# Six output buffers for the expert-product pipeline, and a reordered hand-over from the last attention batch to the routed products

A Trainium2 kernel in raw Bass, reviewed for correctness before it was run.

## The reference

~~~python
import numpy as np
import jax
import jax.numpy as jnp
def _softmax(x, axis=-1):
    return jax.nn.softmax(x, axis=axis)
def _gelu(x):
    return jax.nn.gelu(x, approximate=True)
def _silu(x):
    return jax.nn.silu(x)
def _sigmoid(x):
    return jax.nn.sigmoid(x)
def _layernorm(x, axis=-1, eps=1e-05):
    m = jnp.mean(x, axis=axis, keepdims=True)
    v = jnp.var(x, axis=axis, keepdims=True)
    return (x - m) / jnp.sqrt(v + eps)
def _scatter_add(tgt, idx, src, axis=0):
    return tgt.at[idx].add(src)
def _segment_sum(src, seg, n):
    return jax.ops.segment_sum(src, seg, n)
kernel_name = 'mk_decoder_preln_d1_seqx_r4_3c2e36'
def setup_inputs(seed: int=0):
    np.random.seed(seed)
    _w = jnp.asarray
    def _rec_inputs():
        import jax
        import jax.numpy as jnp
        _rk = jax.random.key(seed)
        x = -0.0005207 + 1.001 * jax.random.normal(jax.random.fold_in(_rk, 1), (8, 256, 512), jnp.float32)
        _lenS = 256 - jax.random.randint(jax.random.fold_in(_rk, 7), (8,), 0, max(1, 256 // 4) + 1, jnp.int32)
        _lenS2 = 256 - jax.random.randint(jax.random.fold_in(_rk, 8), (8,), 0, max(1, 256 // 4) + 1, jnp.int32)
        _ctx_2048P = jax.random.normal(jax.random.fold_in(_rk, 12), (8, 16, 512), jnp.float32)
        _ctx_2048c = jax.random.dirichlet(jax.random.fold_in(_rk, 512), 0.3 * jnp.ones((16,), jnp.float32), (8, 256))
        _ctx_2048t = jnp.einsum('bsk,bkd->bsd', _ctx_2048c, _ctx_2048P)
        _ctx_2048t = _ctx_2048t * jax.lax.rsqrt(jnp.mean(jnp.square(_ctx_2048t)) + 1e-12) * 0.953939
        ctx_2048 = -5.72187e-05 + 0.999849 * (_ctx_2048t + 0.3 * jax.random.normal(jax.random.fold_in(_rk, 612), (8, 256, 512), jnp.float32))
        _validS = jnp.arange(256)[None, :] < _lenS[:, None]
        _validS2 = jnp.arange(256)[None, :] < _lenS2[:, None]
        _causal = jnp.tril(jnp.ones((256, 256), dtype=bool))
        mask_BxSx4224_bf0 = jnp.logical_not(jnp.ones((8, 256, 1056), dtype=bool))
        return (x, ctx_2048, mask_BxSx4224_bf0)
    x, ctx_2048, mask_BxSx4224_bf0 = _rec_inputs()
    def _L0_attn_setup():
        import jax, jax.numpy as jnp
        import numpy as np
        HIDDEN = 512
        HEADS = 16
        HEAD_DIM = HIDDEN // HEADS
        NEG = -10000000000.0
        key = jax.random.key(seed)
        k1, k2, k3 = jax.random.split(key, 3)
        x = jax.random.normal(k1, (2, 512, HIDDEN), dtype=jnp.float32)
        w_qkv = jax.random.normal(k2, (HIDDEN, 3 * HIDDEN), dtype=jnp.float32) / np.sqrt(HIDDEN)
        w_out = jax.random.normal(k3, (HIDDEN, HIDDEN), dtype=jnp.float32) / np.sqrt(HIDDEN)
        return {'x': x, 'w_qkv': w_qkv, 'w_out': w_out}
    _L0_attn_all = _L0_attn_setup()
    _L0_attn_in = {k: v for k, v in _L0_attn_all.items() if k in ('w_qkv', 'w_out')}
    del _L0_attn_all
    def _L0_xattn_setup():
        import jax, jax.numpy as jnp
        import numpy as np
        import math
        DIM = 512
        B, Q_LEN, KV_LEN = (8, 128, 1024)
        key = jax.random.key(seed)
        ks = jax.random.split(key, 8)
        x = jax.random.normal(ks[0], (B, Q_LEN, DIM), dtype=jnp.float32)
        mask = jnp.zeros((B, Q_LEN, KV_LEN + Q_LEN), dtype=bool)
        k_cache = jax.random.normal(ks[1], (B, KV_LEN, DIM), dtype=jnp.float32)
        v_cache = jax.random.normal(ks[2], (B, KV_LEN, DIM), dtype=jnp.float32)
        scale = 1.0 / math.sqrt(DIM)
        wq = jax.random.normal(ks[3], (DIM, DIM), dtype=jnp.float32) * scale
        wk = jax.random.normal(ks[4], (DIM, DIM), dtype=jnp.float32) * scale
        wv = jax.random.normal(ks[5], (DIM, DIM), dtype=jnp.float32) * scale
        wo = jax.random.normal(ks[6], (DIM, DIM), dtype=jnp.float32) * scale
        return {'x': x, 'mask': mask, 'k_cache': k_cache, 'v_cache': v_cache, 'wq': wq, 'wk': wk, 'wv': wv, 'wo': wo}
    _L0_xattn_all = _L0_xattn_setup()
    _L0_xattn_in = {k: v for k, v in _L0_xattn_all.items() if k in ('wq', 'wk', 'wv', 'wo')}
    del _L0_xattn_all
    def _L0_ffn_setup():
        import jax, jax.numpy as jnp
        import numpy as np
        B, S, H, E = (4, 512, 512, 8)
        key = jax.random.key(seed)
        k_x, k_wg, k_w, k_b = jax.random.split(key, 4)
        x = jax.random.normal(k_x, (B, S, H), dtype=jnp.float32)
        wg = jax.random.normal(k_wg, (H, E), dtype=jnp.float32) * (1.0 / np.sqrt(H))
        W = jax.random.normal(k_w, (E, H, H), dtype=jnp.float32) * (1.0 / np.sqrt(H))
        b = jax.random.normal(k_b, (E, H), dtype=jnp.float32) * 0.01
        return {'x': x, 'wg': wg, 'W': W, 'b': b}
    _L0_ffn_all = _L0_ffn_setup()
    _L0_ffn_in = {k: v for k, v in _L0_ffn_all.items() if k in ('wg', 'W', 'b')}
    del _L0_ffn_all
    return {'x': x, 'ctx_2048': ctx_2048, 'mask_BxSx4224_bf0': mask_BxSx4224_bf0, 'L0_attn_w_qkv': _L0_attn_in['w_qkv'], 'L0_attn_w_out': _L0_attn_in['w_out'], 'L0_xattn_wq': _L0_xattn_in['wq'], 'L0_xattn_wk': _L0_xattn_in['wk'], 'L0_xattn_wv': _L0_xattn_in['wv'], 'L0_xattn_wo': _L0_xattn_in['wo'], 'L0_ffn_wg': _L0_ffn_in['wg'], 'L0_ffn_W': _L0_ffn_in['W'], 'L0_ffn_b': _L0_ffn_in['b']}
def reference(x, ctx_2048, mask_BxSx4224_bf0, L0_attn_w_qkv, L0_attn_w_out, L0_xattn_wq, L0_xattn_wk, L0_xattn_wv, L0_xattn_wo, L0_ffn_wg, L0_ffn_W, L0_ffn_b):
    import jax
    import jax.numpy as jnp
    def _L0_attn_ref(x, w_qkv, w_out):
        import jax, jax.numpy as jnp
        import numpy as np
        HIDDEN = 512
        HEADS = 16
        HEAD_DIM = HIDDEN // HEADS
        NEG = -10000000000.0
        b, s, _ = x.shape
        qkv = x @ w_qkv
        qkv = qkv.reshape(b, s, 3, HEADS, HEAD_DIM)
        q, k, v = (qkv[:, :, 0], qkv[:, :, 1], qkv[:, :, 2])
        scale = jnp.sqrt(jnp.float32(HEAD_DIM)).astype(x.dtype)
        q = q / scale
        scores = jnp.einsum('bqhd,bkhd->bhqk', q, k)
        causal_mask = jnp.arange(s)[:, None] >= jnp.arange(s)[None, :]
        scores = jnp.where(causal_mask[None, None], scores, NEG)
        attn = jax.nn.softmax(scores, axis=-1)
        out = jnp.einsum('bhqk,bkhd->bqhd', attn, v).reshape(b, s, HIDDEN)
        return out @ w_out
    def _L0_xattn_ref(x, mask, k_cache, v_cache, wq, wk, wv, wo):
        import jax, jax.numpy as jnp
        import numpy as np
        import math
        DIM = 512
        B, Q_LEN, KV_LEN = (8, 128, 1024)
        q = jnp.einsum('bsd,ed->bse', x, wq)
        k_new = jnp.einsum('bsd,ed->bse', x, wk)
        v_new = jnp.einsum('bsd,ed->bse', x, wv)
        k = jnp.concatenate([k_cache, k_new], axis=1)
        v = jnp.concatenate([v_cache, v_new], axis=1)
        scale = 1.0 / math.sqrt(q.shape[-1])
        scores = jnp.einsum('bqd,bkd->bqk', q, k) * scale
        attn = jax.nn.softmax(scores, axis=-1)
        out = jnp.einsum('bqk,bkd->bqd', attn, v)
        return jnp.einsum('bqd,ed->bqe', out, wo)
    def _L0_ffn_ref(x, wg, W, b):
        import jax, jax.numpy as jnp
        import numpy as np
        B, S, H, E = (4, 512, 512, 8)
        Bv, Sv, Hv = x.shape
        Ev = W.shape[0]
        xt = x.reshape(-1, Hv)
        logits = xt @ wg
        probs = jax.nn.softmax(logits, axis=-1)
        idx = jnp.argmax(probs, axis=-1)
        gate = jnp.take_along_axis(probs, idx[:, None], axis=1)
        onehot = jax.nn.one_hot(idx, Ev, dtype=x.dtype)
        expert_out = jnp.einsum('nh,eoh->neo', xt, W) + b[None, :, :]
        combine = onehot * gate
        out = jnp.einsum('ne,neo->no', combine, expert_out)
        return out.reshape(Bv, Sv, Hv)
    x = x + _L0_attn_ref(_layernorm(x, axis=-1), L0_attn_w_qkv, L0_attn_w_out)
    x = x + _L0_xattn_ref(_layernorm(x, axis=-1), mask_BxSx4224_bf0, ctx_2048, ctx_2048, L0_xattn_wq, L0_xattn_wk, L0_xattn_wv, L0_xattn_wo)
    x = x + _L0_ffn_ref(_layernorm(x, axis=-1), L0_ffn_wg, L0_ffn_W, L0_ffn_b)
    return x
_drawn_inputs = setup_inputs
def setup_inputs(seed=0):
    import zlib
    import numpy as np
    out = dict(_drawn_inputs(seed))
    spreads = {}
    factors = {'L0_ffn_b': 8.0}
    for name, (base, spread) in spreads.items():
        noise = np.random.default_rng([zlib.crc32(name.encode()), seed]).standard_normal(out[name].shape)
        drawn = base * np.exp(spread * noise) if base else spread * noise
        out[name] = jnp.asarray(drawn.astype(out[name].dtype))
    for name, factor in factors.items():
        out[name] = (out[name] * factor).astype(out[name].dtype)
    return out
~~~

## The kernel before

This version passed the check below.

Parts that the change does not touch are left out, as marked.

~~~python
import math
from contextlib import ExitStack
import concourse.bass as bass
from concourse import mybir
F32 = mybir.dt.float32
F32R = mybir.dt.float32r
BF16 = mybir.dt.bfloat16
F16 = mybir.dt.float16
I32 = mybir.dt.int32
U32 = mybir.dt.uint32
ALU = mybir.AluOpType
ACT = mybir.ActivationFunctionType
AX = mybir.AxisListType
P = 128
B, S, D = 8, 256, 512
DC = D // P
TB = S // P
NT = B * TB
H, HD = 16, 32
HG = P // HD
G = H // HG
E = 8
STAGED = 3
CONTEXTS = 2
EPS = 1e-5
NEG = -1e10
BIG = 3e38
# ... lines 28 to 45 left out
CROSS_PLACES = {"q": 0, "k": 1, "v": 2, "o": 7}
# ... lines 47 to 51 left out
def self_attention(nc, ident, x, w_qkv, w_out, x1, xin, xr, xn, x1_out, x1_last_out, stage, stage_in, next_weights,
                   ctx, ctx_t, experts):
    scale = float(HD) ** -0.5
    LN_UNIT = 15.0 * math.log(2.0)
    NPROB, NPT = HG, 2 * HG
    with ExitStack() as cx:
        sb = lambda n, s, d=F32: cx.enter_context(nc.sbuf_tensor(n, s, d))
        ps = lambda n, s: cx.enter_context(nc.psum_tensor(n, s, F32))
        sem = lambda n: cx.enter_context(nc.semaphore(n))
# ... lines 61 to 101 left out
        SLOTS = {0: ["q2"], 1: ["k2"], 2: ["q3"], 3: ["k3"], 4: ["u0"], 5: ["u1"], 6: ["w0"], 7: ["w1"], 8: ["X0", "X1"],
                 10: ["y0"], 11: ["y1"], 12: ["q0"], 13: ["k0"], 14: ["q1"], 15: ["k1"]}
        NEXT, LATE = ("X0", "X1", "q0", "k0", "q1", "k1"), ("y0", "y1")
        ORDER = [j for s in sorted(SLOTS) for j in SLOTS[s]]
        PROLOGUE = [j for j in ORDER if j in NEXT]
        JOBS, HI_JOBS = len(ORDER), len(ORDER) - len(LATE)
        BANK = {j: i % 3 if i < JOBS - 1 else 1 for i, j in enumerate(ORDER)}
        HI_LAG, LO_LAG, DMA_LAG, RINV_LAG, WIDE_LAG, AV_LAG, R_LAG, ON_LAG, OT_HI_LAG, OT_LAG = 1, 2, 2, 2, 3, 7, 7, 8, 9, 10
        LO_JOB_LAG, PARTS_LAG = 1, {"u": 2, "w": 4}
        PASSES = ((0, 0), (1, 0), (0, 1), (1, 1), (2, 0))
        PIECES = ("q0", "k0", "q1", "k1", "q2", "k2", "q3", "k3")
        SPLIT_FIRST = {"X0": ["q0"], "X1": ["k0"], "q0": ["q1"], "k0": ["k1"], "q1": ["q2"], "k1": ["k2"]}
        SPLIT_LATER = {0: ["q3"], 1: ["k3"]}
        WO_LATER = {8: 0, 9: 1, 12: 2, 13: 3}
        CROSS = {(B - 1, "q0"): "q0", (B - 1, "k0"): "q1", (B - 1, "q1"): "q2", (B - 1, "k1"): "q3", (B, "q2"): "k0",
                 (B, "k2"): "k1", (B, "q3"): "k2", (B, "k3"): "k3", (B, "u0"): "v0", (B, "u1"): "v1"}
        NEXT_PIECES = {**{(B - 2, 2 * i + 1): i for i in range(2 * DC)}, **{(B - 1, 2 * i + 5): 2 * DC + i for i in range(DC)}}
        CTX_SLOTS = {(B, 0): 0, (B, 1): 1}
# ... lines 120 to 198 left out
        V_JOBS = ("u0", "u1", "w0", "w1")
# ... lines 200 to 281 left out
        def _(pool):
# ... lines 283 to 315 left out
            def slot(n, h):
# ... lines 317 to 322 left out
                if t is not None:
# ... lines 324 to 326 left out
                    pool.sem_inc(tick_pool, 1)
                    nc.gpsimd.tensor_copy(p_part[:, t % NPROB, 0, :], prob[:, t % NPROB, :]).then_inc(p_hi_done, 1)
                g = group_at(h, WIDE_LAG, n)
                if g is not None:
# ... lines 331 to 365 left out
        CONSTS = 5
        @block.scalar
        def _(act):
# ... lines 369 to 395 left out
            def slot(n, h):
# ... lines 397 to 405 left out
                if g is not None:
                    if g == 0 and not (isinstance(n, int) and n < 1):
                        act.wait_ge(job_done, job_at("y1", n) + 1)
                    act.wait_ge(on_done, groups_before(h, OT_HI_LAG, n) + 1)
                    nc.scalar.copy(ot_hi[:, g, :], o_sb[g % 2][:]).then_inc(ot_hi_done, 1)
# ... lines 411 to 440 left out
        def _(pe):
# ... lines 442 to 503 left out
            def values(g, h, n):
                before, of = groups_before(h, AV_LAG, n), n if h >= AV_LAG else n - 1
                first_use = {0: "u1", G // 2: "w1"}.get(g)
                if first_use:
                    pe.wait_ge(v_mid_done, v_at(first_use, of) + 1)
                wait(pe, on_done, before)
                for j in range(HG):
# ... lines 511 to 513 left out
                for a, z in PASSES:
                    if first_use and a == 2:
                        pe.wait_ge(v_done, v_at(first_use, of) + 1)
                    for k, seen, blocks in ((0, slice(0, S), slice(0, 2)), (1, slice(P, S), slice(2, 3))):
                        for j in range(HG):
# ... lines 519 to 552 left out
        def _(dve):
# ... lines 554 to 561 left out
            def norm_sums(k):
# ... lines 563 to 566 left out
                dve.wait_ge(ln_dve, k * 5 + 4)
                nc.vector.tensor_scalar(veps[:], mv[:, :, 1], EPS, None, ALU.add).then_inc(ln_dve, 1)
            def norm_apply(k, t):
                dve.wait_ge(ln_rstd, k + 1)
# ... lines 571 to 576 left out
            def evac(j, n):
                if j in LATE:
                    dve.wait_ge(job_done, job_at(j, n) + 1)
                    dve.wait_ge(xr_in, 16 * n)
                    rows = xr[:, int(j[1]), :]
                    nc.vector.tensor_tensor(rows, bank(j)[:, :], rows, ALU.add).then_inc(job_ev, 1)
                    return
                dve.wait_ge(job_hi, hi_at(j, n) + 1)
# ... lines 585 to 652 left out
class Routing:
    SLOTS_OF = B * S
    ROWS = E * SLOTS_OF + (E + 3) * P
    STEPS = 8
    def __init__(self, nc, cx):
        sb = lambda n, s, d=F32: cx.enter_context(nc.sbuf_tensor("r_" + n, s, d))
        sem = lambda n: cx.enter_context(nc.semaphore("r_" + n))
        self.table = nc.dram_tensor("slots", [self.ROWS, 2], I32).ap()
# ... lines 661 to 670 left out
        self.ranks_ps = cx.enter_context(nc.psum_tensor("r_ranks", [P, TB + 1, E], F32))
# ... lines 672 to 675 left out
    CONSTS = 8
# ... lines 677 to 703 left out
    def gates(self, nc, dve, n):
        dve.wait_ge(self.ex_done, n + 1)
        nc.vector.tensor_reduce(self.gsum[:], self.ex[:], AX.X, ALU.add).then_inc(self.gsum_done, 1)
        dve.wait_ge(self.gsum_done, n + 1)
        dve.wait_ge(self.token_done, n + 1)
        nc.vector.reciprocal(self.entry[:, :, 1].bitcast(F32), self.gsum[:]).then_inc(self.gate_done, 1)
    def exponentials(self, nc, act, n):
        act.wait_ge(self.diff_done, n + 1)
        nc.scalar.activation(self.ex[:], self.diff[:], ACT.Exp).then_inc(self.ex_done, 1)
    def count(self, nc, pe, n):
        pe.wait_ge(self.onehot_done, n + 1)
        out, oh = self.ranks_ps, self.onehot
# ... lines 716 to 722 left out
    def place_tokens(self, nc, dve, n):
        done = n * self.STEPS
        dve.wait_ge(self.ranks_done, n + 1)
        nc.vector.tensor_tensor(self.place[:], self.ranks_ps[:, 0:TB, :], free_ap(self.next[:], 0, [[0, TB], [1, E]]),
                                ALU.add).then_inc(self.step, 1)
        dve.wait_ge(self.step, done + 5)
        nc.vector.tensor_tensor(self.place[:], self.place[:], self.onehot[:], ALU.mult).then_inc(self.step, 1)
        nc.vector.tensor_tensor(self.next[:], self.next[:], self.ranks_ps[:, TB, :], ALU.add).then_inc(self.step, 1)
        dve.wait_ge(self.step, done + 7)
        nc.vector.tensor_reduce(self.slot[:], self.place[:], AX.X, ALU.add).then_inc(self.step, 1)
        dve.wait_ge(self.step, done + 8)
        dve.wait_ge(self.token_done, n + 1)
# ... lines 735 to 742 left out
    def next_tokens(self, nc, pool, tick, n):
        pool.wait_ge(self.entries_in, (n + 1) * 16 * TB)
        pool.sem_inc(tick, 1)
        nc.gpsimd.tensor_scalar(self.token[:], self.token[:], float(S), None, ALU.add).then_inc(self.consts, 1)
        pool.wait_ge(self.consts, n + self.CONSTS + 1)
        pool.sem_inc(tick, 1)
        nc.gpsimd.tensor_copy(self.entry[:, :, 0], self.token[:]).then_inc(self.token_done, 1)
class Blocks:
    COUNT = NT + E - 1
    AHEAD, LOOK = 6, 3
    RX = 6
    KNOWN = -(-((B - 1) * S - E * (P - 1)) // P)
    PLACES = (0, 1, 2)
    REST = COUNT + LOOK - KNOWN
    CONSTS = 9
    def __init__(self, nc, cx, x2n, stage):
        sb = lambda n, s, d=F32: cx.enter_context(nc.sbuf_tensor("k_" + n, s, d))
        sem = lambda n: cx.enter_context(nc.semaphore("k_" + n))
# ... lines 761 to 844 left out
    def number_of(self, i, k):
        return i * self.RX + k
    def turn(self, i, k):
        return i + k // self.RX
    def entries(self, sp, table, i, k):
        m = self.number_of(i, k)
        if k >= self.RX:
            sp.wait_ge(self.tab_in[k % self.RX], 16 * self.turn(i, k))
        row = sp.value_load(self.at_i[0:1, m:m + 1] if isinstance(m, int) else self.at_i[0:1, bass.ds(m, 1)],
                            min_val=0, max_val=Routing.ROWS - P)
        place = self.tab[:, m, :] if isinstance(m, int) else self.tab[:, bass.ds(m, 1), :].rearrange("p o c -> p (o c)")
        sp.dma_start(place, table[bass.ds(row, P), :]).then_inc(self.tab_in[k % self.RX], 16)
    def rows(self, k, columns):
        place, part = divmod(k % self.RX, self.RX // STAGED)
        first_column = part * 2 * D
        return self.stage[self.PLACES[place]][:].rearrange("p c n -> p (c n)")[:, first_column + columns.start:
                                                                  first_column + columns.stop]
    def gather(self, pool, tick, k, batches):
        pool.sem_inc(tick, 1)
        pool.indirect_dma_start(self.rows(k, slice(0, 2 * D)), None, self.x2n[0:batches * S, :],
                                bass.IndirectOffsetOnAxis(ap=self.gather_no[:, k % self.RX, :], axis=0),
                                bounds_check=batches * S - 1, oob_is_err=False).then_inc(self.rows_in[k % self.RX], 16)
    def first_numbers(self, nc, act, blocks):
        for k in blocks:
# ... lines 869 to 875 left out
class ExpertWeights:
    BUFFER = (0, 1, 0, 1, 3, 2, 4, 5)
    def __init__(self, nc, cx, stage, xin, xn):
        sb = lambda n: cx.enter_context(nc.sbuf_tensor(n, [P, DC, E * D], F32R))
        sem = lambda n: cx.enter_context(nc.semaphore("e_" + n))
# ... lines 881 to 883 left out
        self.loaded = [sem(f"in{i}") for i in range(max(self.BUFFER) + 1)]
    def add_stages(self, bias_sb, x2_sb, xn3_sb):
        self.stage += [[bias_sb[:, 0:DC * D].rearrange("p (c n) -> p c n", c=DC)], self.rows, [x2_sb[:], xn3_sb[:]]]
    def place(self, e, start=0, stop=D):
# ... lines 888 to 900 left out
    def high(self, nc, act, e):
# ... lines 902 to 905 left out
        m.then_inc(self.hi_done, 1)
    def low(self, engine, e, pieces=range(DC)):
        hi, lo = self.place(e)
        engine.wait_ge(self.hi_done, e + 1)
        if e and pieces[0] == 0:
            self.wait_split(engine, e - 1)
        for c in pieces:
            part, chunks = next(p for p in self.parts(e) if c in range(p[1].start, p[1].stop))
            engine.tensor_tensor(lo[:, c, :], part[:, c - chunks.start, :], hi[:, c, :].bitcast(F32), ALU.subtract)\
                .then_inc(self.split, 1)
    def wait_split(self, engine, e):
        engine.wait_ge(self.split, e * DC + DC)
    def last_in(self, b):
        return max(e for e in range(E) if self.BUFFER[e] == b)
def cross_attention(nc, ident, routing, blocks, products, x1, x1_out, x1_last_out, ctx, ctx_t, wo, wg, wg_t,
                    x2n, x2n_out, xin, xr, xn, x2_sb, xn3_sb, bias, bias_sb, bias_in, stage, w, experts):
    scale = float(D) ** -0.5
    RING = 7
    KEYS = 2 * S
    KC = KEYS // P
    with ExitStack() as cx:
        sb = lambda n, s, d=F32: cx.enter_context(nc.sbuf_tensor("b_" + n, s, d))
        sem = lambda n: cx.enter_context(nc.semaphore("b_" + n))
# ... lines 929 to 951 left out
        ring = [cx.enter_context(nc.psum_tensor(f"b_bank{i}", [P, D], F32)) for i in range(RING)]
# ... lines 953 to 964 left out
        ORDER = ("X0 X1 s0 s1 q0 q1 p0 p1 q2 q3 o0 o1 o2 o3 k0 y0 y1 k1 k2 k3 v0 v1").split()
        BEFORE_LAST = ORDER[:-1] + "Y0 Y1 v1 l0 l1".split()
        FRONT = "Xqkv"
        DOTS = {"k1": 1, "k2": 1, "k3": 1, "v0": 2, "v1": 2, "+X1": 2, "+s0": 2, "+s1": 1, "+q0": 1, "+q1": 1, "+p1": 1,
                "+q2": 1}
        assert sum(DOTS.values()) == TB * E
        def dots_behind(j, n):
            def part(key):
                first = sum(c for i, c in enumerate(DOTS.values()) if i < list(DOTS).index(key)) if key in DOTS else 0
                return range(first, first + DOTS.get(key, 0))
            return part(j) if order(n) is ORDER else (), part("+" + j) if has_routing(n) else ()
        LAST = "s0 s1 p0 p1 o0 o1 o2 o3 y0 y1 Y0 Y1 l0 l1".split()
        ev_jobs = lambda js: [j for j in js if j[0] != "s"]
        hi_jobs = lambda js: [j for j in js if j[0] not in "syYl"]
        def order(n):
            return ORDER if not isinstance(n, int) or n < B - 2 else BEFORE_LAST if n < B - 1 else LAST
        def count(j, n, kind):
            more = len(kind(BEFORE_LAST)) - len(kind(ORDER)) if order(n) is LAST else 0
            return n * len(kind(ORDER)) + more + kind(order(n)).index(j)
        done_at = lambda j, n: count(j, n, list) + 1
        ev_at = lambda j, n: count(j, n, ev_jobs) + 1
# ... lines 986 to 1005 left out
            return {"X": lambda: (xt_hi[:, :, toks], xt_lo[:, :, toks], chunked),
                    "q": lambda: (qt_hi[:, i, :], qt_lo[:, i, :], b[:, 0:S]),
                    "k": lambda: (kt_hi[:, i, S:], kt_lo[:, i, S:], b[:, 0:S]),
                    "v": lambda: (v_hi[:, TB + i, :], v_lo[:, TB + i, :], b[:, :]),
                    "p": lambda: (pt_hi[:, 2 * i:2 * i + 2, :], pt_lo[:, 2 * i:2 * i + 2, :],
                                  b[:, :].rearrange("p (c n) -> p c n", c=2)),
                    "o": lambda: (ot_hi[:, i, :], ot_lo[:, i, :], b[:, 0:S])}[j[0]]()
        last_ot_hi, last_ot_lo = ((t[:].rearrange("p k n -> p (k n)")).rearrange("p (c n) -> p c n", c=DC)
                                  for t in (products.xt_hi, products.xt_lo))
        products.take(ring, (xr[:, 0, :], xr[:, 1, :], prob[:, 0, :]))
        block = cx.enter_context(nc.Block())
        @block.sync
        def _(sp):
            chunks = lambda t: t.rearrange("(c p) n -> p c n", p=P)
            channels = lambda b: ctx_t[b * D:(b + 1) * D, :] if isinstance(b, int) else ctx_t[bass.ds(b * D, D), :]
            half = E * D // 2
            def load_bias(i):
                sp.dma_start(bias_sb[:, i * half:(i + 1) * half],
                             bass.AP(tensor=bias.tensor, offset=bias.offset + i * half, ap=[[0, P], [1, half]]))\
# ... lines 1025 to 1033 left out
            sp.wait_ge(x1_last_out, 16)
            sp.dma_start(xr[:], batch_rows(x1, 0)).then_inc(xr_in, 16)
            sp.dma_start(wg_sb[:], chunks(wg)).then_inc(wg_in, 16)
            for e in (0, 1):
# ... lines 1038 to 1041 left out
            def batch(n, more, load):
                if load:
# ... lines 1044 to 1049 left out
                    sp.dma_start(cin, batch_rows(ctx, n + 2)).then_inc(c_in, 16)
                sp.wait_ge(job_ev, ev_at("y1", n))
                sp.dma_start(batch_rows(x2n[:, 0:D], n), x2_sb[:]).then_inc(x2_out, 16)
                if more:
                    sp.dma_start(xr[:], batch_rows(x1, n + 1)).then_inc(xr_in, 16)
                sp.wait_ge(xn3_ready, (n + 1) * TB)
                sp.dma_start(batch_rows(x2n[:, D:], n), xn3_sb[:]).then_inc(xn3_out, 16)
            batch(0, True, True)
# ... lines 1058 to 1079 left out
            for stored in x2n_out:
                sp.wait_ge(stored, 16 * B)
            sp.wait_ge(job_done, done_at("Y1", B - 1))
            experts.load(sp, w, 7)
            products.sync(sp)
        @block.gpsimd
        def _(pool):
# ... lines 1087 to 1122 left out
                pool.wait_ge(ln3_dve, (B - 1) * 5 + 3 * (t + 1))
                nc.gpsimd.tensor_tensor(rstd[:, 1, t:t + 1], veps[:, 1, t:t + 1], expo[:, t:t + 1], ALU.pow)\
                    .then_inc(ln3_rstd, 1)
            blocks.first_gather(nc, pool, tick_pool, experts, 0)
            blocks.first_gather(nc, pool, tick_pool, experts, 1)
            rstd_tile(0)
            blocks.first_gather(nc, pool, tick_pool, experts, 2)
            blocks.first_gather(nc, pool, tick_pool, experts, 3)
            rstd_tile(1)
            pool.wait_ge(xn3_ready, B * TB)
            experts.low(nc.gpsimd, 6, (0, 1))
            blocks.first_gather(nc, pool, tick_pool, experts, 4)
            blocks.first_gather(nc, pool, tick_pool, experts, 5)
            products.pool(pool)
        FREE = {("q3", B - 2): (0,), ("k3", B - 2): (1,), ("v1", B - 2): (2,), ("p1", B - 1): (3, 4), ("o3", B - 1): (5,)}
        @block.scalar
        def _(act):
            def hi_part(j, n):
                act.wait_ge(job_done, done_at(j, n))
                hi, _, src = parts_of(j, n)
# ... lines 1143 to 1178 left out
        def _(pe):
            def wait_bank(j, n):
# ... lines 1181 to 1188 left out
                if last[0] == "s":
                    pe.wait_ge(ex_done, of * TB + int(last[1]) + 1)
                else:
                    pe.wait_ge(job_ev, ev_at(last, of))
            def job(j, n):
                wait_bank(j, n)
# ... lines 1195 to 1198 left out
                if j[0] in "XY":
                    if j == "X0":
                        wait(pe, xn_ready, n * TB)
                    if j[0] == "Y":
                        pe.wait_ge(xn3_ready, n * TB + i + 1)
                    src = {"X": xn, "Y": xn3_sb}[j[0]]
                    for c in chunks:
# ... lines 1206 to 1223 left out
                elif j[0] == "p":
                    pe.wait_ge(ex_done, n * TB + i + 1 if order(n) is LAST else (n + 1) * TB)
                    for c in chunks if order(n) is LAST else ():
                        m = nc.tensor.transpose(b[:, c * P:(c + 1) * P], prob[:, i, c * P:(c + 1) * P], ident[:])
# ... lines 1228 to 1231 left out
                elif j[0] == "o":
                    if i == 0:
                        pe.wait_ge(job_ev, ev_at("p1", n))
                        wait(pe, c_split, n)
                    keys = range(KC)
# ... lines 1237 to 1239 left out
                elif j[0] == "y":
                    if i == 0:
                        pe.wait_ge(job_ev, ev_at("o3", n))
                    if i == 0 and isinstance(n, int) and n == 0:
                        pe.wait_ge(wo_split, 2)
# ... lines 1245 to 1248 left out
                else:
                    if order(n) is LAST:
                        pe.wait_ge(job_ev, ev_at(f"Y{i}", n))
                    elif i == 0:
                        pe.wait_ge(job_ev, ev_at("Y1", n))
                    if i == 0:
                        pe.wait_ge(wg_in, 16)
# ... lines 1256 to 1271 left out
        def _(dve):
            def norm_stats(which, k, src, done):
# ... lines 1274 to 1279 left out
                dve.wait_ge(done, k * 5 + 4)
                nc.vector.tensor_scalar(veps[:, which, :], mv[:, which, :, 1], EPS, None, ALU.add).then_inc(done, 1)
            def norm_apply(which, dst, src, ready):
                for t in range(TB):
# ... lines 1284 to 1304 left out
            def scores_max(j, n):
# ... lines 1306 to 1310 left out
                nc.vector.tensor_scalar(nmax[:, q:q + 1], smax[:, q:q + 1], -scale, None, ALU.mult).then_inc(mx_done, 1)
            def add_output(j, n):
                i = int(j[1])
                if i == 0:
# ... lines 1315 to 1318 left out
                nc.vector.scalar_tensor_tensor(x2_sb[:, i, :], bank(j, n)[:, :], rinv[:, i:i + 1], xr[:, i, :],
                                               ALU.mult, ALU.add).then_inc(job_ev, 1)
            def move_rows(j, n):
                dve.wait_ge(job_done, done_at(j, n))
                nc.vector.tensor_copy(xt3[:, :, int(j[1]) * P:(int(j[1]) + 1) * P],
                                      bank(j, n)[:, :].rearrange("p (c n) -> p c n", c=DC)).then_inc(job_ev, 1)
            def move_logits(j, n):
                dve.wait_ge(job_done, done_at(j, n))
                nc.vector.tensor_copy(routing.logits[:, int(j[1]), :], bank(j, n)[:, 0:E]).then_inc(job_ev, 1)
            def dot(i, n):
# ... lines 1329 to 1331 left out
                if i == 0:
                    dve.wait_ge(xn3_ready, (n + 1) * TB)
                    dve.sem_inc(tick, 1)
                if i >= 2 or has_routing(n):
# ... lines 1336 to 1340 left out
            def batch(n):
                of = {"s": scores_max, "y": add_output, "Y": move_rows, "l": move_logits}
                for j in order(n):
# ... lines 1344 to 1366 left out
                    if j == "y1":
                        dve.wait_ge(job_ev, ev_at("y1", n))
                        dve.sem_inc(tick, 1)
                        norm_stats(1, n, x2_sb, ln3_dve)
                    if j in ("p1", "o1") and (not isinstance(n, int) or n < B - 2):
                        (ln2_stats if j == "p1" else ln2_apply)(n + 2)
            def tile_stats(t, n):
                first = n * 5 + 3 * t
                dve.wait_ge(job_ev, ev_at(f"y{t}", n))
                dve.sem_inc(tick, 1)
                nc.vector.bn_stats(stats[:, 1, t, :], x2_sb[:, t, :]).then_inc(ln3_dve, 1)
                dve.wait_ge(ln3_dve, first + 1)
                dve.sem_inc(tick, 1)
                nc.vector.bn_aggr(mv[:, 1, t, :], stats[:, 1, t, :]).then_inc(ln3_dve, 1)
                dve.wait_ge(ln3_dve, first + 2)
                nc.vector.tensor_scalar(veps[:, 1, t:t + 1], mv[:, 1, t, 1:2], EPS, None, ALU.add).then_inc(ln3_dve, 1)
            def tile_apply(t, n):
                if t == 0:
                    wait(dve, xn3_out, 16 * n)
                dve.wait_ge(ln3_rstd, n + 1 + t)
                nc.vector.tensor_scalar(xn3_sb[:, t, :], x2_sb[:, t, :], mv[:, 1, t, 0:1], rstd[:, 1, t:t + 1],
                                        ALU.subtract, ALU.mult).then_inc(xn3_ready, 1)
            def last_batch(n):
                dve.wait_ge(job_ev, ev_at("l1", n - 1))
                dve.sem_inc(tick, 1)
                routing.choose(nc, dve, n - 1)
# ... lines 1393 to 1400 left out
                nc.vector.reciprocal(rinv[:], rsum[:]).then_inc(rinv_done, 1)
                blocks.known_blocks(nc, dve, routing)
                experts.low(nc.vector, 3, (0, 1))
                lo_part("o0", n)
                lo_part("o1", n)
                experts.low(nc.vector, 3, (2, 3))
                lo_part("o2", n)
                lo_part("o3", n)
                experts.low(nc.vector, 4)
                experts.low(nc.vector, 5, (0, 1))
                add_output("y0", n)
                tile_stats(0, n)
                experts.low(nc.vector, 5, (2,))
                tile_apply(0, n)
                experts.low(nc.vector, 5, (3,))
                add_output("y1", n)
                tile_stats(1, n)
            def last_rows(n):
                tile_apply(1, n)
                move_rows("Y0", n)
                move_rows("Y1", n)
            def last_choice(n):
                move_logits("l0", n)
                move_logits("l1", n)
                dve.wait_ge(job_ev, ev_at("l1", n))
                dve.sem_inc(tick, 1)
                routing.choose(nc, dve, n)
                routing.gates(nc, dve, n)
                routing.place_tokens(nc, dve, n)
            batch(0)
            dve.wait_ge(routing.consts, Routing.CONSTS)
            with dve.Fori(1, B - 2) as n:
# ... lines 1433 to 1436 left out
class Products:
    N = B * S
    BLOCKS, AHEAD, LOOK, RX, KNOWN = Blocks.COUNT, Blocks.AHEAD, Blocks.LOOK, Blocks.RX, Blocks.KNOWN
    BEHIND = 5
    FIRST = 11
    YB = 3
# ... lines 1443 to 1446 left out
    def __init__(self, nc, cx, ident, routing, blocks, experts, x2n_out, bias_sb, bias_in, out):
        sb = lambda n, s, d=F32: cx.enter_context(nc.sbuf_tensor("c_" + n, s, d))
        sem = lambda n: cx.enter_context(nc.semaphore("c_" + n))
        self.nc, self.ident, self.routing, self.blocks, self.experts = nc, ident, routing, blocks, experts
        self.x2n_out, self.bias_sb, self.bias_in, self.out = x2n_out, bias_sb, bias_in, out
        self.xt_hi, self.xt_lo = sb("xt_hi", [P, 2, D], F32R), sb("xt_lo", [P, 2, D], F32R)
        self.scatter_no = sb("scatter_no", [P, self.RX, 1], U32)
        self.out_done = [sem(f"out_done{i}") for i in range(self.RX)]
        self.tick_pool, self.tick_act = sem("tick_pool"), sem("tick_act")
        self.gather_no_done, self.scatter_no_done = sem("gather_no_done"), sem("scatter_no_done")
        self.t_done, self.xt_hi_done, self.xt_done = sem("t_done"), sem("xt_hi_done"), sem("xt_done")
        self.y_done, self.bias_done, self.fin_done = sem("y_done"), sem("bias_done"), sem("fin_done")
    def take(self, banks, y_sb):
        self.t_ps, self.y_ps, self.y_sb = banks[0:2], banks[2:2 + self.YB], y_sb
    def blocks_loop(self, engine, step):
        for k in range(self.FIRST):
            step(0, k)
        with engine.Fori(0, (self.BLOCKS - self.FIRST) // self.RX) as i:
            for k in range(self.FIRST, self.FIRST + self.RX):
                step(i, k)
    def column(self, t, i, k, c):
        return t[:, k, c:c + 1] if isinstance(i, int) else t[:, bass.ds(i * self.RX + k, 1), c]
    def sync(self, sp):
        routing, blocks = self.routing, self.blocks
        BLOCKS, LOOK, RX, KNOWN = self.BLOCKS, self.LOOK, self.RX, self.KNOWN
# ... lines 1472 to 1478 left out
                blocks.entries(sp, routing.table, i, k)
    def pool(self, pool):
        nc, routing, blocks, experts = self.nc, self.routing, self.blocks, self.experts
        BLOCKS, AHEAD, RX, KNOWN, BEHIND, YB, N = self.BLOCKS, self.AHEAD, self.RX, self.KNOWN, self.BEHIND, self.YB, self.N
        number_of, turn, tick_pool = blocks.number_of, blocks.turn, self.tick_pool
        gather_no_done, scatter_no_done, fin_done, out_done = (self.gather_no_done, self.scatter_no_done, self.fin_done,
                                                               self.out_done)
        out, y_sb, scatter_no, x2n_out = self.out, self.y_sb, self.scatter_no, self.x2n_out
        routing.store_entries(nc, pool, tick_pool, B - 1)
        def gather(i, k):
            m = number_of(i, k)
            batches = B - 1 if isinstance(i, int) and k < KNOWN else B
            if isinstance(i, int) and k == KNOWN:
                for stored in x2n_out:
                    pool.wait_ge(stored, 16 * B)
            pool.wait_ge(gather_no_done, m + 1 - AHEAD)
            blocks.gather(pool, tick_pool, k, batches)
        def scatter(i, k):
            m = number_of(i, k)
            pool.wait_ge(fin_done, m + 1)
            pool.wait_ge(scatter_no_done, m + 1)
            pool.sem_inc(tick_pool, 1)
            pool.indirect_dma_start(out, bass.IndirectOffsetOnAxis(ap=scatter_no[:, k % RX, :], axis=0),
                                    y_sb[k % YB], None, bounds_check=N - 1, oob_is_err=False)\
                .then_inc(out_done[k % RX], 16)
        def step(i, k):
            if k >= AHEAD:
                gather(i, k)
            if k >= BEHIND:
                scatter(i, k - BEHIND)
        self.blocks_loop(pool, step)
        for m in range(BLOCKS - BEHIND, BLOCKS):
            scatter(0, m)
        for k in range(BLOCKS - RX, BLOCKS):
            pool.wait_ge(out_done[k % RX], 16 * (turn(0, k) + 1))
    def act(self, act):
        nc, routing, blocks, experts = self.nc, self.routing, self.blocks, self.experts
        BLOCKS, AHEAD, LOOK, RX = self.BLOCKS, self.AHEAD, self.LOOK, self.RX
        number_of, turn, column, tab, tab_in = blocks.number_of, blocks.turn, self.column, blocks.tab, blocks.tab_in
        gather_no, scatter_no, tick_act = blocks.gather_no, self.scatter_no, self.tick_act
        gather_no_done, scatter_no_done = self.gather_no_done, self.scatter_no_done
        t_done, xt_hi_done, xt_hi, t_ps = self.t_done, self.xt_hi_done, self.xt_hi, self.t_ps
        def gather_numbers(i, k):
            act.wait_ge(tab_in[k % RX], (turn(i, k) + 1) * 16)
            act.sem_inc(tick_act, 1)
            nc.scalar.copy(gather_no[:, k % RX, :], column(tab, i, k, 0)).then_inc(gather_no_done, 1)
        def scatter_numbers(i, k):
            nc.scalar.copy(scatter_no[:, k % RX, :], column(tab, i, k, 0)).then_inc(scatter_no_done, 1)
        def step(i, k):
            m = number_of(i, k)
            act.wait_ge(t_done, m + 1)
            nc.scalar.copy(xt_hi[:, k % 2, :], t_ps[k % 2][:, :]).then_inc(xt_hi_done, 1)
            if k + LOOK >= AHEAD:
                gather_numbers(i, k + LOOK)
            if k >= 1:
                scatter_numbers(i, k - 1)
            if isinstance(i, int) and k == 1:
                routing.exponentials(nc, act, B - 1)
            if isinstance(i, int) and k == 3:
                experts.high(nc, act, 7)
        self.blocks_loop(act, step)
        scatter_numbers(0, BLOCKS - 1)
    def pe(self, pe, last_job):
        nc, ident, routing, blocks, experts = self.nc, self.ident, self.routing, self.blocks, self.experts
        BLOCKS, RX, KNOWN, YB = self.BLOCKS, self.RX, self.KNOWN, self.YB
# ... lines 1544 to 1547 left out
        def transposes(i, k):
            m = number_of(i, k)
            pe.wait_ge(rows_in[k % RX], (turn(i, k) + 1) * 16)
            if k >= 2:
                pe.wait_ge(xt_done, m - 1)
# ... lines 1553 to 1556 left out
        def product(i, k, behind=None):
# ... lines 1558 to 1562 left out
            pe.wait_ge(xt_done, m + 1)
            pe.wait_ge(experts.split, e * DC + DC)
            if k >= YB:
                pe.wait_ge(bias_done, m + 1 - YB)
            y = three_pass(nc.tensor.matmul, y_ps[k % YB][:, :],
                           ([xt_hi[:, k % 2, c * P:(c + 1) * P] for c in range(DC)],
                            [xt_lo[:, k % 2, c * P:(c + 1) * P] for c in range(DC)]),
                           ([wt_hi[:, c, bass.ds(e * D, D)] for c in range(DC)],
                            [wt_lo[:, c, bass.ds(e * D, D)] for c in range(DC)]), behind=behind)
            y.then_inc(y_done, 1)
        def last_logits():
            last_job("l0")
            last_job("l1")
        within_first = {DC: lambda: last_job("Y1"), 2 * DC: last_logits}
        def step(i, k):
            transposes(i, k)
            if k >= 1:
                product(i, k - 1, within_first if isinstance(i, int) and k == 1 else None)
            if isinstance(i, int) and k == 1:
                routing.count(nc, pe, B - 1)
        self.blocks_loop(pe, step)
        product(0, BLOCKS - 1)
    def dve(self, dve, behind_low):
        nc, routing, blocks, experts = self.nc, self.routing, self.blocks, self.experts
        BLOCKS, RX, KNOWN, YB = self.BLOCKS, self.RX, self.KNOWN, self.YB
        number_of, turn, rows, owner_i = blocks.number_of, blocks.turn, blocks.rows, blocks.owner_i
        column, tab, bias_sb, bias_in, out_done = self.column, blocks.tab, self.bias_sb, self.bias_in, self.out_done
        t_ps, y_ps, y_sb, xt_hi, xt_lo = self.t_ps, self.y_ps, self.y_sb, self.xt_hi, self.xt_lo
        xt_hi_done, xt_done, y_done, bias_done, fin_done = (self.xt_hi_done, self.xt_done, self.y_done, self.bias_done,
                                                            self.fin_done)
        LOWS = {4: (6, (2, 3)), 5: (7, range(DC))}
        FINISH = {0: (), 1: (), 2: (0,), 3: (1, 2)}
        def finish(i, k):
            m = number_of(i, k)
            if k == KNOWN:
                dve.wait_ge(blocks.owner_done, 1)
            e = dve.value_load(owner_i[0:1, bass.ds(m, 1)] if not isinstance(m, int) else owner_i[0:1, m:m + 1],
                               min_val=0, max_val=E - 1)
            if k >= YB:
                dve.wait_ge(out_done[(k - YB) % RX], (turn(i, k - YB) + 1) * 16)
            if isinstance(i, int) and k == 0:
                dve.wait_ge(bias_in, 32)
            dve.wait_ge(y_done, m + 1)
            nc.vector.tensor_tensor(y_sb[k % YB], y_ps[k % YB][:, :], bias_sb[:, bass.ds(e * D, D)], ALU.add)\
                .then_inc(bias_done, 1)
            dve.wait_ge(bias_done, m + 1)
            gate = column(tab, i, k, 1).bitcast(F32)
            nc.vector.scalar_tensor_tensor(y_sb[k % YB], y_sb[k % YB], gate, rows(k, slice(0, D)),
                                           ALU.mult, ALU.add).then_inc(fin_done, 1)
        def step(i, k):
            m = number_of(i, k)
            dve.wait_ge(xt_hi_done, m + 1)
            nc.vector.tensor_tensor(xt_lo[:, k % 2, :], t_ps[k % 2][:, :], xt_hi[:, k % 2, :].bitcast(F32),
                                    ALU.subtract).then_inc(xt_done, 1)
            if isinstance(i, int) and k in behind_low:
                behind_low[k]()
            if isinstance(i, int) and k == 1:
# ... lines 1620 to 1626 left out
def program(nc, x, ctx, ctx_t, w_qkv, w_out, wq, wk, wv, wo, wg, wg_t, w, bias, out):
    with ExitStack() as cx:
        ident = cx.enter_context(nc.sbuf_tensor("ident", [P, P], F32))
        x1 = nc.dram_tensor("x1", [B * S, D], F32).ap()
        x2n = nc.dram_tensor("x2n", [B * S, 2 * D], F32).ap()
        stage_tensor = lambda i: cx.enter_context(nc.sbuf_tensor(f"stage{i}", [P, DC, D], F32))
        stage = [stage_tensor(i) for i in range(STAGED)]
        sem = lambda n: cx.enter_context(nc.semaphore(n))
        x1_out, x1_last_out, x2n_out = sem("x1_out"), sem("x1_last_out"), (sem("x2_out"), sem("xn3_out"))
        rows_tensor = lambda n: cx.enter_context(nc.sbuf_tensor(n, [P, TB, D], F32))
# ... lines 1637 to 1643 left out
        bias_sb, bias_in = cx.enter_context(nc.sbuf_tensor("bias_sb", [P, E * D], F32)), sem("bias_in")
# ... lines 1645 to 1649 left out
def kernel(x, ctx_2048, mask_BxSx4224_bf0, L0_attn_w_qkv, L0_attn_w_out, L0_xattn_wq, L0_xattn_wk, L0_xattn_wv,
# ... lines 1651 to 1663 left out
    args = [nc.dram_tensor(n, a.shape, mybir.dt.from_np(a.dtype), kind="ExternalInput").ap()
            for n, a in arrays.items()]
    out = nc.dram_tensor("result", [B * S, D], F32, kind="ExternalOutput").ap()
# ... lines 1667 to 1670 left out
~~~

## The change

The product phase gets six `y_sb` buffers instead of three, taken from SBUF that is idle by then (`prob[:, 1, :]`, the `unwanted` scratch, `x2_sb[:, 0, :]`). A block's result therefore waits only for the scatter six blocks earlier. The last batch runs `Y0 l0 Y1 l1`, so the first tile's logits come early, and `l1` and the rank count are hidden inside the first product. Expert 5's and 6's low parts move off the critical path, and the scalar engine asks for the first unknown blocks' gather numbers later, so it stalls less on the final routing.

~~~diff
--- before.py
+++ after.py
@@ -972,9 +972,9 @@
             def part(key):
                 first = sum(c for i, c in enumerate(DOTS.values()) if i < list(DOTS).index(key)) if key in DOTS else 0
                 return range(first, first + DOTS.get(key, 0))
             return part(j) if order(n) is ORDER else (), part("+" + j) if has_routing(n) else ()
-        LAST = "s0 s1 p0 p1 o0 o1 o2 o3 y0 y1 Y0 Y1 l0 l1".split()
+        LAST = "s0 s1 p0 p1 o0 o1 o2 o3 y0 y1 Y0 l0 Y1 l1".split()
         ev_jobs = lambda js: [j for j in js if j[0] != "s"]
         hi_jobs = lambda js: [j for j in js if j[0] not in "syYl"]
         def order(n):
             return ORDER if not isinstance(n, int) or n < B - 2 else BEFORE_LAST if n < B - 1 else LAST
@@ -1011,9 +1011,10 @@
                                   b[:, :].rearrange("p (c n) -> p c n", c=2)),
                     "o": lambda: (ot_hi[:, i, :], ot_lo[:, i, :], b[:, 0:S])}[j[0]]()
         last_ot_hi, last_ot_lo = ((t[:].rearrange("p k n -> p (k n)")).rearrange("p (c n) -> p c n", c=DC)
                                   for t in (products.xt_hi, products.xt_lo))
-        products.take(ring, (xr[:, 0, :], xr[:, 1, :], prob[:, 0, :]))
+        wide = unwanted[:].rearrange("p a n -> p (a n)").bitcast(F32)
+        products.take(ring, (xr[:, 0, :], xr[:, 1, :], prob[:, 0, :], prob[:, 1, :], wide, x2_sb[:, 0, :]))
         block = cx.enter_context(nc.Block())
         @block.sync
         def _(sp):
             chunks = lambda t: t.rearrange("(c p) n -> p c n", p=P)
@@ -1128,10 +1129,8 @@
             rstd_tile(0)
             blocks.first_gather(nc, pool, tick_pool, experts, 2)
             blocks.first_gather(nc, pool, tick_pool, experts, 3)
             rstd_tile(1)
-            pool.wait_ge(xn3_ready, B * TB)
-            experts.low(nc.gpsimd, 6, (0, 1))
             blocks.first_gather(nc, pool, tick_pool, experts, 4)
             blocks.first_gather(nc, pool, tick_pool, experts, 5)
             products.pool(pool)
         FREE = {("q3", B - 2): (0,), ("k3", B - 2): (1,), ("v1", B - 2): (2,), ("p1", B - 1): (3, 4), ("o3", B - 1): (5,)}
@@ -1406,22 +1405,23 @@
                 experts.low(nc.vector, 3, (2, 3))
                 lo_part("o2", n)
                 lo_part("o3", n)
                 experts.low(nc.vector, 4)
-                experts.low(nc.vector, 5, (0, 1))
+                experts.low(nc.vector, 5, (0,))
                 add_output("y0", n)
                 tile_stats(0, n)
+                experts.low(nc.vector, 5, (1,))
+                add_output("y1", n)
+                tile_apply(0, n)
+                tile_stats(1, n)
+                move_rows("Y0", n)
+                tile_apply(1, n)
+            def last_rows(n):
+                move_logits("l0", n)
                 experts.low(nc.vector, 5, (2,))
-                tile_apply(0, n)
-                experts.low(nc.vector, 5, (3,))
-                add_output("y1", n)
-                tile_stats(1, n)
-            def last_rows(n):
-                tile_apply(1, n)
-                move_rows("Y0", n)
                 move_rows("Y1", n)
             def last_choice(n):
-                move_logits("l0", n)
+                experts.low(nc.vector, 5, (3,))
                 move_logits("l1", n)
                 dve.wait_ge(job_ev, ev_at("l1", n))
                 dve.sem_inc(tick, 1)
                 routing.choose(nc, dve, n)
@@ -1456,8 +1456,9 @@
         self.gather_no_done, self.scatter_no_done = sem("gather_no_done"), sem("scatter_no_done")
         self.t_done, self.xt_hi_done, self.xt_done = sem("t_done"), sem("xt_hi_done"), sem("xt_done")
         self.y_done, self.bias_done, self.fin_done = sem("y_done"), sem("bias_done"), sem("fin_done")
     def take(self, banks, y_sb):
+        assert len(y_sb) == self.RX
         self.t_ps, self.y_ps, self.y_sb = banks[0:2], banks[2:2 + self.YB], y_sb
     def blocks_loop(self, engine, step):
         for k in range(self.FIRST):
             step(0, k)
@@ -1484,8 +1485,9 @@
         gather_no_done, scatter_no_done, fin_done, out_done = (self.gather_no_done, self.scatter_no_done, self.fin_done,
                                                                self.out_done)
         out, y_sb, scatter_no, x2n_out = self.out, self.y_sb, self.scatter_no, self.x2n_out
         routing.store_entries(nc, pool, tick_pool, B - 1)
+        experts.low(nc.gpsimd, 6, (0, 1))
         def gather(i, k):
             m = number_of(i, k)
             batches = B - 1 if isinstance(i, int) and k < KNOWN else B
             if isinstance(i, int) and k == KNOWN:
@@ -1498,9 +1500,9 @@
             pool.wait_ge(fin_done, m + 1)
             pool.wait_ge(scatter_no_done, m + 1)
             pool.sem_inc(tick_pool, 1)
             pool.indirect_dma_start(out, bass.IndirectOffsetOnAxis(ap=scatter_no[:, k % RX, :], axis=0),
-                                    y_sb[k % YB], None, bounds_check=N - 1, oob_is_err=False)\
+                                    y_sb[k % RX], None, bounds_check=N - 1, oob_is_err=False)\
                 .then_inc(out_done[k % RX], 16)
         def step(i, k):
             if k >= AHEAD:
                 gather(i, k)
@@ -1512,9 +1514,9 @@
         for k in range(BLOCKS - RX, BLOCKS):
             pool.wait_ge(out_done[k % RX], 16 * (turn(0, k) + 1))
     def act(self, act):
         nc, routing, blocks, experts = self.nc, self.routing, self.blocks, self.experts
-        BLOCKS, AHEAD, LOOK, RX = self.BLOCKS, self.AHEAD, self.LOOK, self.RX
+        BLOCKS, AHEAD, LOOK, RX, KNOWN = self.BLOCKS, self.AHEAD, self.LOOK, self.RX, self.KNOWN
         number_of, turn, column, tab, tab_in = blocks.number_of, blocks.turn, self.column, blocks.tab, blocks.tab_in
         gather_no, scatter_no, tick_act = blocks.gather_no, self.scatter_no, self.tick_act
         gather_no_done, scatter_no_done = self.gather_no_done, self.scatter_no_done
         t_done, xt_hi_done, xt_hi, t_ps = self.t_done, self.xt_hi_done, self.xt_hi, self.t_ps
@@ -1523,14 +1525,17 @@
             act.sem_inc(tick_act, 1)
             nc.scalar.copy(gather_no[:, k % RX, :], column(tab, i, k, 0)).then_inc(gather_no_done, 1)
         def scatter_numbers(i, k):
             nc.scalar.copy(scatter_no[:, k % RX, :], column(tab, i, k, 0)).then_inc(scatter_no_done, 1)
+        NUMBERS = {**{k: () for k in range(AHEAD - LOOK)}, KNOWN - LOOK: (), KNOWN - LOOK + 1: (KNOWN,),
+                   KNOWN - LOOK + 2: (KNOWN + 1, KNOWN + 2)}
+        assert KNOWN - LOOK + 2 < self.FIRST
         def step(i, k):
             m = number_of(i, k)
             act.wait_ge(t_done, m + 1)
             nc.scalar.copy(xt_hi[:, k % 2, :], t_ps[k % 2][:, :]).then_inc(xt_hi_done, 1)
-            if k + LOOK >= AHEAD:
-                gather_numbers(i, k + LOOK)
+            for of in NUMBERS.get(k, (k + LOOK,)):
+                gather_numbers(i, of)
             if k >= 1:
                 scatter_numbers(i, k - 1)
             if isinstance(i, int) and k == 1:
                 routing.exponentials(nc, act, B - 1)
@@ -1569,18 +1574,16 @@
                             [xt_lo[:, k % 2, c * P:(c + 1) * P] for c in range(DC)]),
                            ([wt_hi[:, c, bass.ds(e * D, D)] for c in range(DC)],
                             [wt_lo[:, c, bass.ds(e * D, D)] for c in range(DC)]), behind=behind)
             y.then_inc(y_done, 1)
-        def last_logits():
-            last_job("l0")
-            last_job("l1")
-        within_first = {DC: lambda: last_job("Y1"), 2 * DC: last_logits}
+        within_first = {2: lambda: last_job("l1"), 2 * DC: lambda: routing.count(nc, pe, B - 1)}
         def step(i, k):
             transposes(i, k)
+            if isinstance(i, int) and k == 0:
+                last_job("l0")
+                last_job("Y1")
             if k >= 1:
                 product(i, k - 1, within_first if isinstance(i, int) and k == 1 else None)
-            if isinstance(i, int) and k == 1:
-                routing.count(nc, pe, B - 1)
         self.blocks_loop(pe, step)
         product(0, BLOCKS - 1)
     def dve(self, dve, behind_low):
         nc, routing, blocks, experts = self.nc, self.routing, self.blocks, self.experts
@@ -1597,18 +1600,18 @@
             if k == KNOWN:
                 dve.wait_ge(blocks.owner_done, 1)
             e = dve.value_load(owner_i[0:1, bass.ds(m, 1)] if not isinstance(m, int) else owner_i[0:1, m:m + 1],
                                min_val=0, max_val=E - 1)
-            if k >= YB:
-                dve.wait_ge(out_done[(k - YB) % RX], (turn(i, k - YB) + 1) * 16)
+            if k >= RX:
+                dve.wait_ge(out_done[k % RX], turn(i, k) * 16)
             if isinstance(i, int) and k == 0:
                 dve.wait_ge(bias_in, 32)
             dve.wait_ge(y_done, m + 1)
-            nc.vector.tensor_tensor(y_sb[k % YB], y_ps[k % YB][:, :], bias_sb[:, bass.ds(e * D, D)], ALU.add)\
+            nc.vector.tensor_tensor(y_sb[k % RX], y_ps[k % YB][:, :], bias_sb[:, bass.ds(e * D, D)], ALU.add)\
                 .then_inc(bias_done, 1)
             dve.wait_ge(bias_done, m + 1)
             gate = column(tab, i, k, 1).bitcast(F32)
-            nc.vector.scalar_tensor_tensor(y_sb[k % YB], y_sb[k % YB], gate, rows(k, slice(0, D)),
+            nc.vector.scalar_tensor_tensor(y_sb[k % RX], y_sb[k % RX], gate, rows(k, slice(0, D)),
                                            ALU.mult, ALU.add).then_inc(fin_done, 1)
         def step(i, k):
             m = number_of(i, k)
             dve.wait_ge(xt_hi_done, m + 1)
~~~

## The check

The check is the build for the chip, then a run in the instruction-level simulator with its race detector on. The run must end, and the outputs must be finite and agree with the reference within bounds. The ways it can end:

A. it passes
B. a data race: two accesses to the same memory (SBUF, PSUM or DRAM) that nothing orders, a PSUM bank conflict among them
C. a semaphore race: a wait that different increments can meet, or an increment or clear that is not ordered with a wait and can change what the wait sees
D. deadlock or hang: instructions wait on each other for ever, whether the build finds the cycle, the simulator stops, or the run times out
E. NaN or inf turns up in an output or on the way
F. wrong values: finite, but they differ from the reference by more than the check allows
G. a read of memory that was never written or still holds another tile's data, or an access out of bounds
H. the build refuses the kernel: no space, an operand or instruction that the hardware rules do not allow, or a check of the builder such as low-precision accumulation
I. the chip stops the program with an error

## The review, before the run

**Constants.** KNOWN = 7, COUNT = 23, RX = 6 and YB = 3. The block loop runs k = 0..10 and then two trips of 11..16.

**Output buffers.** `finish` waits `out_done[k % RX]` for `turn(i, k) * 16`.
- For m = 6 the value is 16 (scatter 0). For m = 11 it is 16 (scatter 5). For m = 22 it is 48 (scatters 4, 10, 16).
- Scatter m can raise that semaphore only after `fin_done`, so no other increment meets the wait. The closing Pool waits still fit.
- `y_ps` stays at k % 3, guarded by `bias_done`.

**New buffer aliases.**
- `prob[:, 1, :]`: last read by l1, through `xt3`, before `finish(0,3)`.
- `x2_sb[:, 0, :]`: holds expert 7's raw chunk 0. ACT splits it at step 3 and DVE's `low(7)` runs at step 5 after `hi_done`. `finish(0,5)` runs at step 6, on the same engine and later.
- `wide`: needs 2 KiB per partition. `unwanted` is not shown, but the two-deep dot scratch and the `bitcast(F32)` fit [P, 2, 512] of a 2-byte type. Its earlier writers appear to be DVE dots of finished batches.

**`scatter_no` reuse (least trusted).**
- ACT's `scatter_numbers(k-1)` overwrites the slot of scatter k-7.
- The old wait on block k-3 happened to order that scatter's completion through `xt_done`. The new wait reaches only block k-10.
- What remains is Pool order: scatter k-7 is issued before gather k, whose `rows_in` leads through transposes(k) and `t_done` to ACT.
- The old kernel already relied on exactly this for block 22. Its trailing `scatter_numbers` followed only xt_lo(20), while the wait for scatter 16 sat in finish(19), after xt_lo(20). That version passed, so this ordering suffices.

**Job order and banks.**
- PE issues Y0, then l0 and Y1 in step 0, then l1 inside product 0. DVE evacuates Y0, l0, Y1, l1. Both match `LAST`, so `done_at` and `ev_at` agree.
- Y0/l0/Y1/l1 use banks 5/4/6/5. Product 1 takes bank 3 after o0 waited for p1's evacuation. Product 2 takes bank 4 after l1 waited for `ev_at("Y1")`, which includes l0.
- l1 (bank 5) and `count` (the ranks bank) sit inside the open group in bank 2. The zero region is one bank, so they do not disturb it.
- Two hidden lines matter: the PE list that stops after Y0, and `three_pass` accepting key 2.

**Deadlock.**
- `tile_apply(1)` now precedes DVE step 0. It needs `rstd_tile(1)`, behind gathers 2 and 3, which need experts 2 and 3 split, done earlier in `last_batch`.
- Gather 4 needs split 24, reached in `last_choice` at DVE step 1. Step 1 needs rows 0 and 1 and l1, not rows 4.
- l1 waits for Y1's evacuation in `last_rows`. `count` waits for `onehot_done`, which follows l1. ACT's exponentials follow `choose`. There is no cycle.
- Pool's `low(6, (0, 1))` follows `store_entries`, also fed by step 1. DVE's `low(7)` waits for 28.

**Shared `split`.** Pool's and DVE's halves of expert 6 are now unordered, but no wait stands between 24 and 28. Pool increments after seeing 24, and 28 needs all four. `low(7)` starts after 28. Chunks are disjoint.

**Gather numbers.** Steps 3, 5, 6 and 7 produce 6, 7, (8, 9) and 10, still in order. Gather 7 waits for ACT step 5 and gathers 8 and 9 for step 6. Those steps need rows 5 and 6 only. `gather_no` slots were freed by completed gathers.

**Other checks.**
- `ln3_dve` and `ln3_rstd` counts keep their order.
- Expert 7's load still waits for both stores and Y1.
- The arithmetic is unchanged, so numerics hold.

Chances: A 78%, B 8%, C 2%, D 5%, E 1%, F 2%, G 1%, H 3%, I 0%.

Forecast: A

## The result

The version failed with a data race.

~~~text
RaceCondition: Single-core race (core 0)
WRITE(x2_sb) without proper synchronization with prior op READ(x2_sb) which is DVE instruction #1600, but this WRITE is only synchronized with DVE instructions through #1598.
Prior Instruction I-8849 : DVE TensorTensor wait:S[e_split]>=28 out=[dt.float32r@w_lo_set+3584:[[16384, 128], [1, 512]]] in=[dt.float32@x2_sb_set:[[1024, 128], [1, 512]], dt.float32@w_hi_set+3584:[[16384, 128], [1, 512]]] op=AluOpType.subtract  update:S[e_split]++1
Current Instruction I-8865 : DVE TensorTensor out=[dt.float32@x2_sb_set:[[1024, 128], [1, 512]]] in=[dt.float32@b_bank4_set:[[512, 128], [1, 512]], dt.float32@bias_sb_set:R[DVE_tmp_8870][[4096, 128], [1, 512]]] op=AluOpType.add  update:S[c_bias_done]++1
~~~

## The repair

A later version passed the same check. Against the failing version:

~~~diff
--- before.py
+++ after.py
@@ -1597,18 +1597,20 @@
         FINISH = {0: (), 1: (), 2: (0,), 3: (1, 2)}
         def finish(i, k):
             m = number_of(i, k)
             if k == KNOWN:
                 dve.wait_ge(blocks.owner_done, 1)
             e = dve.value_load(owner_i[0:1, bass.ds(m, 1)] if not isinstance(m, int) else owner_i[0:1, m:m + 1],
                                min_val=0, max_val=E - 1)
             if k >= RX:
                 dve.wait_ge(out_done[k % RX], turn(i, k) * 16)
+            elif k == RX - 1:
+                experts.wait_split(dve, E - 1)
             if isinstance(i, int) and k == 0:
                 dve.wait_ge(bias_in, 32)
             dve.wait_ge(y_done, m + 1)
             nc.vector.tensor_tensor(y_sb[k % RX], y_ps[k % YB][:, :], bias_sb[:, bass.ds(e * D, D)], ALU.add)\
                 .then_inc(bias_done, 1)
             dve.wait_ge(bias_done, m + 1)
             gate = column(tab, i, k, 1).bitcast(F32)
             nc.vector.scalar_tensor_tensor(y_sb[k % RX], y_sb[k % RX], gate, rows(k, slice(0, D)),
                                            ALU.mult, ALU.add).then_inc(fin_done, 1)
~~~

## Why

The fault is the sixth output buffer. The change passes `x2_sb[:, 0, :]` to `products.take` as `y_sb[5]`. That memory is also the landing place of expert 7's raw weights: `BUFFER` ends in 5, and `add_stages` makes `stage[5]` equal to `[x2_sb[:], xn3_sb[:]]`.

The two instructions in the message can be identified from the code.

- **Prior, I-8849.** It writes `w_lo_set+3584`. Since 3584 = 7 · 512, this is expert 7's columns, chunk 0. It waits for `e_split` >= 28 = 6 · 4 + 4, which is `self.wait_split(engine, e - 1)` in `low` for e = 7. It is the first of the four subtracts that `LOWS` puts at `5: (7, range(DC))`, and it reads `x2_sb` at offset 0.
- **Current, I-8865.** It adds `b_bank4` and `bias_sb` into `x2_sb` at offset 0 and increments `c_bias_done`. `y_ps` is `banks[2:5]` and 5 % 3 = 2, so bank 4 fits block 5. `y_sb[5 % 6]` is the new buffer. This is the first write in `finish` for block 5.

Both run on the vector engine, the read earlier in program order. The checker does not count that order. It wants a semaphore chain from the read's completion to the write, and none of the waits before the write gives one:

- `if k >= RX` is false for k = 5, so `out_done` is not waited for. For k = 5 there is no earlier scatter from the buffer that such a wait could cover in any case.
- `dve.wait_ge(y_done, m + 1)` leads back through PE's product of block 5. That product waits for `xt_done` >= 6, raised by step 5's `xt_lo` subtract, which stands at the head of the step, before the code that can issue `low(7)`.
- The product also waits for `experts.split` at `e * DC + DC`. That reaches 32 only if block 5 belongs to expert 7; `e` is loaded at run time.

So the write is ordered with vector instructions through #1598, while the read is #1600. The read raises `split`, but no wait that is sure to need that increment stands before the write. The scalar engine's read of the same bytes is covered, because `low` waits for `hi_done`.

Before the change the output buffers were `xr[:, 0, :]`, `xr[:, 1, :]` and `prob[:, 0, :]`, so `finish` never wrote expert 7's stage.

The repair adds `elif k == RX - 1: experts.wait_split(dve, E - 1)`. `wait_split` waits for `split` >= 7 · 4 + 4 = 32, the total of all eight experts' increments. It therefore passes only after all four subtracts of `low(7)` have completed, the one that reads `x2_sb[:, 0, :]` included. The branch is taken once, for block 5, the first use of that buffer. Later uses have k >= RX and wait for `out_done`, whose scatter follows from that first write.

The wait cannot block on itself: the tool's numbering puts the first subtract earlier on the same engine, and the other three follow it in the same call of `low`. It is a real ordering edge on the read's completion, so it cures the missing order and does not merely quiet the checker. The whole repair is these two lines, and the repaired version passed. The job reorder, the moved `low` calls, `NUMBERS` and the other new buffers therefore needed no change.

Not settled: which instruction is #1598, since part of the vector engine's `step` is left out. The run stopped at this message, so the values it would have produced are not shown.

## On a chip

Harm on a chip is not shown. The Trainium skill's "TensorE: Matmul & The Clock Gate" calls the vector engine's queue strict FIFO, and its "VectorE: DVE Perf Modes" measures stale data between vector instructions only for reads after writes, gone with one intervening vector op; here the write follows the read and the rest of `low(7)` stands between them. No page measures this write-after-read case, so probably only the checker objects, but that is an inference.

## The review in hindsight

The review found the exact overlap: `x2_sb[:, 0, :]` "holds expert 7's raw chunk 0". It then closed the point with "`finish(0,5)` runs at step 6, on the same engine and later." That takes program order on one engine as synchronisation, and it was not checked against how this kernel treats its own vector engine.

The printed code argues against it. `finish` puts `dve.wait_ge(bias_done, m + 1)` between two adjacent vector instructions, and `place_tokens` waits on `self.step` before it overwrites `self.next`, which an earlier vector instruction had read. Both waits also serve a read after a write (the second one of `self.place`), so they are a hint and not proof.

Following the printed waits in front of the write would have found no sure order: `out_done` is skipped for k = 5, and `y_done`, unless block 5 belongs to expert 7, reaches back only to step 5's `xt_done`, ahead of `low(7)`. The distrust went to `scatter_no`, which needed no repair.

## What to carry to other kernels

When a retired buffer gets a new role, list its last readers and its last writers on every engine, the new writer's own included, and name what orders the new write after each of them, such as a semaphore raised on or after its completion that the new writer waits for. Under this race detector, "same engine, later in program order" did not close a write after a read on the vector engine. Check the first use of a rotating buffer separately: a reuse guard such as `if k >= RX` protects only against the ring's own earlier turn, not against the memory's previous owner.
